# A change to a kernel

A Trainium2 kernel in raw Bass. Each change is traced through the code before it is run; then its result is given, and at the end why.

## The inputs

From the reference program:

~~~python
kernel_name = 'mk_early_fusion_d1_tok_img768_r4_4321bd'
~~~

The reference program's inputs, by name, type and shape:

~~~text
x: float32 [4, 3, 64, 64]
txt: float32 [4, 128, 192]
L0_tok_conv_w: float32 [192, 3, 4, 4]
L0_tok_conv_b: float32 [192]
L0_tok_k_w: float32 [96, 192]
L0_tok_k_b: float32 [96]
L0_tok_v_w: float32 [96, 192]
L0_tok_v_b: float32 [96]
L0_tok_q_w: float32 [96, 192]
L0_tok_q_b: float32 [96]
L0_tok_proj_w: float32 [192, 96]
L0_tok_proj_b: float32 [192]
L0_attn_Wqkv: float32 [192, 576]
L0_attn_bqkv: float32 [576]
L0_attn_Wb1: float32 [192, 128]
L0_attn_Wb2: float32 [128, 60]
L0_attn_temperature: float32 [1]
L0_attn_Wproj: float32 [192, 192]
L0_attn_bproj: float32 [192]
L0_attn_ln_w: float32 [192]
L0_attn_ln_b: float32 [192]
L0_attn_mn_w: float32 [16]
L0_attn_mn_b: float32 [16]
L0_ffn_router_w: float32 [8, 192]
L0_ffn_w1: float32 [8, 512, 192]
L0_ffn_w2: float32 [8, 192, 512]
~~~

## The kernel

This version passes the check below. Parts that the changes do not touch are left out, as marked.

~~~python
from contextlib import ExitStack
from math import log, prod
import concourse.bass as bass
from concourse import mybir
ALU = mybir.AluOpType
ACT = mybir.ActivationFunctionType
F32 = mybir.dt.float32
F16 = mybir.dt.float16
BF16 = mybir.dt.bfloat16
I32 = mybir.dt.int32
U32 = mybir.dt.uint32
AX_X = mybir.AxisListType.X
P = 128
# ... lines 14 to 17 left out
KD = 96
NP1 = 3 * 4 * 4 + 1
CT = 3
T = B * CT
IT = NI // P
H = 12
DH = D // H
SLOT = 4 * DH
# ... lines 26 to 28 left out
VS = 64.0
FS = 4.0
HIDDEN = -1e30
VE = DH + 1
R = 128
E = 8
FI = 512
MC = FI // P
NS = T * 2 + E - 1
NSP = NS + 1
LEAD = 7
STEP = 8
LAG = 2
assert (NS - LEAD) % STEP == 0
WIN = STEP + LAG
WINDOWS = [0] + list(range(LEAD - LAG, NS - LAG, STEP))
assert WIN * 3 < 32 and LEAD <= WIN
# ... lines 46 to 51 stand in the diff
W2L = W2H + MC * D
XW = W2L + MC * D
STG = 2048
EPS = 1e-5
PI = 3.141592653589793
RSQRT_MAGIC = float(0x5F3759DF)
NO_TOKEN = 100000.0
def build(nc, A, x2_dram, y_dram, out):
    with ExitStack() as ctx:
        def sb(name, shape, dt=F32):
            return ctx.enter_context(nc.sbuf_tensor(name, shape, dt))
        def sem(name):
            return ctx.enter_context(nc.semaphore(name))
        bank = [ctx.enter_context(nc.psum_tensor(f"bank{i}", [P, 512], F32)) for i in range(8)]
        def parts_of(name, *shapes):
            sizes = [prod(s[1:]) for s in shapes]
            whole = places.setdefault(name, sb(name, [P, max_words[name]]) if name not in places else None)
            views, at_ = [], 0
            for shape, n in zip(shapes, sizes):
                view = whole[0:shape[0], at_:at_ + n]
                names = "abc"[:len(shape) - 1]
                if len(names) > 1:
                    view = view.rearrange("p (" + " ".join(names) + ") -> p " + " ".join(names), **dict(zip(names, shape[1:])))
                views.append(view)
                at_ += n
            assert at_ <= max_words[name]
            return views
        places = {}
        max_words = {"first_place": 2 * CT * D, "second_place": 2 * CT * D, "fourth_place": 2 * D, "third_place": 2 * (D + 2 * D + 3 * R + D)}
        wtok, btok, pjt = parts_of("first_place", (DC, 2, 3 * KD), (1, 3 * KD), (KD, D))
        (o,) = parts_of("first_place", (P, 2, CT * H * DH))
        o = o.rearrange("p b (h e) -> p b h e", e=DH)
        (bias_half,) = parts_of("first_place", (1, 3 * D))
        bias_half = bias_half.bitcast(F16).rearrange("p (v n) -> p v n", v=2)
        bq, pr = parts_of("second_place", (1, 3 * D), (P, T, 4 * H))
        (x2,) = parts_of("second_place", (P, 2, CT * D))
# ... lines 88 to 95 stand in the diff
        (passed,) = parts_of("fourth_place", (1, NSP, E))
        ident = sb("ident", [P, P])
        ident16 = sb("ident16", [P, P], F16)
        ident_b = sb("ident_b", [P, P], BF16)
        hidden = sb("hidden", [P, P], BF16)
        before = sb("before", [P, P])
        ones = sb("ones", [P, P])
# ... lines 103 to 105 left out
        qT, kT = (qkT[:, i, :].bitcast(F16).rearrange("p (b n) -> p b n", b=2) for i in range(2))
# ... lines 107 to 113 left out
        at_half = sb("at_half", [P, 2, HG, G, P], F16)
# ... lines 115 to 125 left out
        w_half = sb("w_half", [P, 2, 2, 3 * D + R + E], F16)
# ... lines 127 to 141 left out
        xT = atm[:].rearrange("p i g l -> p (i g l)")[:, B * NI:B * NI + 4 * P].bitcast(F16).rearrange("p (b c n) -> p b c n", b=2, c=4)
        qk = sb("qk", [P, T, 2 * H, 4, DH], F16)
# ... lines 144 to 149 left out
        v32 = sb("v32", [P, T * H, DH])
        vg = sb("vg", [P, T * H, 2, VE], F16)
        state = sb("state", [P, G * HG * VE])
        st_half = sb("st_half", [P, 2, 2, G * HG * VE], F16)
        den_sq = sb("den_sq", [P, 2, CT * H])
        den_eps = sb("den_eps", [P, 1])
        vmean = sb("vmean", [P, 2, H])
        oT = sb("oT", [DC + 1, CT, 2, P])
        xr = sb("xr", [P, 2 * CT, 2 * D], F16)
        wr = sb("wr", [DC, 2, E])
        std = sb("std", [P, T])
        r2 = sb("r2", [P, T])
# ... lines 162 to 187 stand in the diff
        pow8 = sb("pow8", [1, WIN])
        packf = sb("packf", [1, len(WINDOWS), WIN])
        packs = sb("packs", [1, len(WINDOWS), 2])
        packi = sb("packi", [1, len(WINDOWS), 2], I32)
        expert = sb("expert", [1, len(WINDOWS)], I32)
        imp = sb("imp", [P, E])
        gate = sb("gate", [P, 2, T])
        xg = carve(4 * D).bitcast(F16).rearrange("p (k c) -> p k c", k=4)
        xe = carve(3 * P).bitcast(F16).rearrange("p (k c) -> p k c", k=2)
        act32 = carve(2 * FI).rearrange("p (k c) -> p k c", k=2)
        acth = carve(FI).bitcast(F16).rearrange("p (k c) -> p k c", k=2)
        actl = carve(FI).bitcast(F16).rearrange("p (k c) -> p k c", k=2)
        actT = carve(2 * FI).bitcast(F16).rearrange("p (k v n) -> p k v n", k=2, v=2)
        ye = carve(4 * D).rearrange("p (k c) -> p k c", k=4)
# ... lines 202 to 206 left out
        s_pool_step = sem("pool_step")
# ... lines 208 to 223 left out
        s_step = sem("step")
# ... lines 225 to 293 left out
        s_x2_stored = [sem(f"x2_stored{i}") for i in range(2)]
        s_w_loaded = [sem(f"w_loaded{i}") for i in range(2 * T // CT)]
        s_w_high = sem("w_high")
        s_w_low = sem("w_low")
        s_iota_ready = sem("iota_ready")
        s_ls_ready = sem("ls_ready")
# ... lines 300 to 305 stand in the diff
        s_onehot_ready = sem("onehot_ready")
        s_cole_ready = sem("cole_ready")
        s_colb_ready = sem("colb_ready")
        s_imp_ready = sem("imp_ready")
        s_src_mm = sem("src_mm")
        s_rows_ready = sem("rows_ready")
# ... lines 312 to 354 left out
        def twice(t, n):
            return eb[:, t % 2, n * D:(n + 1) * D].rearrange("p (h e) -> p h e", e=DH).unsqueeze(2).broadcast_to([P, H, 2, DH])
# ... lines 357 to 365 left out
        def _(sp):
            for dst, src in ((cwb, A["cwb"]), (wtok, A["wtok"]), (btok, A["btok"]), (unit, A["unit"]), (pjt, A["pjt"]), (pjb, A["pjb"])):
                sp.dma_start(dst[:], src).then_inc(s_tok_loaded, 16)
# ... lines 369 to 382 left out
            for dst, src_ in ((wq[:, :, 0:3 * D + R], A["wq"]), (lnw[:], A["lnw"]), (lnb[:], A["lnb"]), (bq, A["bqkv"]),
                             (wb2[:], A["wb2"]), (wp[0:DC, :, 0:D], A["wp"]), (mnw[:], A["mnw"]), (mnb[:], A["mnb"]),
                             (bp[DC:DC + 1, :], A["bproj"]), (temp[:], A["temp"]), (wr[:], A["wr"])):
                sp.dma_start(dst, src_).then_inc(s_attn_loaded, 16)
# ... lines 387 to 404 left out
            for b in range(B):
                for k in range(2):
                    r0 = k * NTOK + b * CT * P
# ... lines 408 to 413 left out
        def _(pool):
            step = [0]
            def link(ins):
                step[0] += 1
                ins.then_inc(s_pool_step, 1)
                pool.wait_ge(s_pool_step, step[0])
            pool.memset(ident[:], 0.0).then_inc(s_pool_step, 1)
# ... lines 421 to 427 stand in the diff
            pool.wait_ge(s_pool_step, 7)
            for m in (ident, ident16, ident_b):
                pool.affine_select(out=m[:], in_=m[:], compare_op=ALU.not_equal, fill=1.0, base=0,
# ... lines 431 to 444 stand in the diff
            pool.tensor_tensor(w_half[:, 1, 0, :], wq[:, 0, :], w_half[:, 0, 0, :], ALU.subtract).then_inc(s_wqlow_ready, 1)
            pool.tensor_tensor(w_half[0:D - P, 1, 1, :], wq[0:D - P, 1, :], w_half[0:D - P, 0, 1, :], ALU.subtract).then_inc(s_wqlow_ready, 1)
            def x_low(t):
                pool.wait_ge(s_xhigh_ready, 2 * (t + 1))
                pool.tensor_tensor(xs[:, t % 2, P:2 * P], xn[:, t % 2, 0:P], xs[:, t % 2, 0:P], ALU.subtract).then_inc(s_xlow_ready, 1)
                pool.tensor_tensor(xs[:, t % 2, P + D:2 * D], xn[:, t % 2, P:D], xs[:, t % 2, 2 * P:P + D], ALU.subtract).then_inc(s_xlow_ready, 1)
            x_low(0)
            x_low(1)
            for t in range(T):
# ... lines 454 to 458 left out
                pool.tensor_tensor(half_of(t, 1, 1), twice(t, 1), half_of(t, 1, 0), ALU.subtract).then_inc(s_klow_ready, 1)
            def gated_values(b):
                w = slice(b * CT * H, (b + 1) * CT * H)
                g_ = gate1[:].rearrange("p t h -> p (t h)")[:, w]
                pool.tensor_tensor(v32[:, w, :], v32[:, w, :], g_.unsqueeze(2).broadcast_to([P, CT * H, DH]), ALU.mult).then_inc(s_gated, 1)
            def values_low(b):
                w = slice(b * CT * H, (b + 1) * CT * H)
                pool.wait_ge(s_vhigh_ready, b + 1)
                pool.tensor_tensor(vg[:, w, 1, 0:DH], v32[:, w, :], vg[:, w, 0, 0:DH], ALU.subtract).then_inc(s_vg_ready, 1)
            def rows_low(b):
                pool.wait_ge(s_xhi_ready, 2 * (b + 1))
                xrow, xf = xr[:, b % 2 * CT:(b % 2 + 1) * CT, :], x2[:, b % 2, :, :]
                pool.tensor_tensor(xrow[:, :, P:2 * P], xf[:, :, 0:P], xrow[:, :, 0:P], ALU.subtract).then_inc(s_xlo_ready, 1)
                pool.tensor_tensor(xrow[:, :, P + D:2 * D], xf[:, :, P:D], xrow[:, :, 2 * P:P + D], ALU.subtract).then_inc(s_xlo_ready, 1)
            def state_low(t):
                pool.wait_ge(s_sthigh_ready, st_count(t) + 1)
                pool.tensor_tensor(st_half[:, t % 2, 1, :], state[:], st_half[:, t % 2, 0, :], ALU.subtract).then_inc(s_state_ready, 1)
            def normed_heads(b):
                pool.wait_ge(s_rstd_ready, b + 1)
                pool.tensor_tensor(o[:, b % 2], o[:, b % 2], nwt[:, 1, :].unsqueeze(2).broadcast_to([P, CT * H, DH]), ALU.mult).then_inc(s_ohat_ready, 1)
# ... lines 479 to 495 left out
            for b in range(1, B):
                rows_low(b)
            def gather(i):
                if i >= 4:
                    pool.wait_ge(s_xe_mm, i - 3)
# ... lines 501 to 506 stand in the diff
            pool.wait_ge(s_rank_mm, 1)
# ... lines 508 to 514 stand in the diff
                if i + 4 < NSP:
                    gather(i + 4)
                if i >= 3:
                    scatter(i - 3)
        @block.tensor
        def _(pe):
# ... lines 521 to 588 left out
            for j in range(2):
                pe.matmul(bank[7][:, D:D + E], ones[0:DC, :], wr[:, j, :], start=(j == 0), stop=(j == 1))
# ... lines 591 to 620 left out
            def x_t(t):
# ... lines 622 to 626 left out
                ps = bank[t % 2][:, 0:3 * P // 2].bitcast(F16)
# ... lines 628 to 665 left out
            def heads_t(t):
# ... lines 667 to 670 left out
                for half, u, full, free in ((0, use0["tr", t], s_t0_full, s_t0_free), (1, use1["tr", t], s_t1_full, s_t1_free)):
                    if u:
                        pe.wait_ge(free, u)
                    for g in range(G):
                        h0 = half * H + g * HG
                        mm = pe.transpose(bank[half][:, 0:G * P // 2].bitcast(F16)[:, g * P:(g + 1) * P], qk[:, t, h0:h0 + HG].rearrange("p h s e -> p (h s e)"), ident16[:])
# ... lines 677 to 690 left out
            def masked_scores(t, half):
# ... lines 692 to 697 left out
                for i in range(HG):
                    pe.matmul(bank[2 + 2 * half + i][:, 0:GB * P].rearrange("p (g l) -> p g l", g=GB), ident_b[:], hidden[:].unsqueeze(1).broadcast_to([P, GB, P]),
# ... lines 700 to 815 left out
            pe.wait_ge(s_t1_free, len(use1))
            project_to(column(1, 0), oT[:, 2]).then_inc(s_last_proj, 1)
            def keep_busy(n):
                for _ in range(n):
                    pe.matmul(bank[6][:, 256:512], ident16[:], w_half[:, 0, 0, 0:256], start=False, stop=False, skip_group_check=True)
# ... lines 821 to 835 stand in the diff
            def rows_t(i, k, rnd, first=False):
                pe.wait_ge(s_gathered[k], 16 * (rnd + 1))
                if not first:
                    pe.wait_ge(s_xe_ready, i - 1)
                ps = bank[k % 2][:, 0:3 * P // 2].bitcast(F16)
# ... lines 841 to 857 left out
            def act_t(i, k, first=False):
# ... lines 859 to 863 left out
                for v, half in enumerate((acth, actl)):
                    ps = bank[6 + v][:, 0:FI // 2].bitcast(F16)
# ... lines 866 to 910 left out
        def _(act):
            def weights_high(n):
                w, high, _low = staged(n)
                act.wait_ge(s_w_loaded[n], 16 * (2 if jobs[n][0] == "w1b" else 1))
                act.activation(high, w, ACT.Copy, scale=WS).then_inc(s_w_high, 1)
            for dst, src_ in ((wq[0:DC, 0, 3 * D + R:], A["wr"][:, 0, :]), (wq[DC:P, 0, 3 * D + R:], A["wr"][0:P - DC, 1, :]),
                              (wq[0:D - P, 1, 3 * D + R:], A["wr"][P - DC:DC, 1, :]), (wq[D - P:P, 1, 3 * D + R:], A["wr"][P - DC:DC, 1, :])):
                act.dma_start(dst, src_).then_inc(s_wr_loaded, 16)
            act.wait_ge(s_setup_mm, 2)
            act.activation(wv, bank[2][0:NP1, 0:D], ACT.Copy).then_inc(s_wv_ready, 1)
            for i in range(2):
                act.wait_ge(s_g_mm, i + 1)
                act.activation(gsb[:, i * 512:(i + 1) * 512], bank[7][0:NP1, :], ACT.Copy).then_inc(s_g_ready, 1)
# ... lines 924 to 927 left out
            for i in range(B):
                act.wait_ge(s_vp_mm, i + 1)
                act.activation(vs[:, i * IT:(i + 1) * IT, :].rearrange("p a d -> p (a d)"), bank[5 + i % 2][:, 0:IT * D], ACT.Copy).then_inc(s_vp_ready, 1)
            def softmax(b):
# ... lines 932 to 934 left out
                for n in range(IT):
                    i = b * IT + n
                    act.activation(prob[:, b % 2, n, :], bank[b % 2][:, n * NI:(n + 1) * NI], ACT.Exp, bias=nbias[:, i:i + 1],
                                   scale=KD ** -0.5, accum_out=rsum[:, i:i + 1]).then_inc(s_prob_ready, 1)
            def himg(b):
                act.wait_ge(s_himg_mm, b + 1)
                act.wait_ge(s_rinv_ready, b + 1)
                for n in range(IT):
                    i = b * IT + n
                    act.activation(h[:, b * CT + n, :], bank[5 + b % 2][:, n * D:(n + 1) * D], ACT.Copy, scale=rinv[:, i:i + 1]).then_inc(s_himg_ready, 1)
# ... lines 945 to 947 left out
            for b in range(B):
# ... lines 949 to 951 left out
                if b == 1:
                    act.wait_ge(s_wq_ready, 5)
                    act.activation(w_half[:, 0, :, :], wq, ACT.Copy).then_inc(s_wqhigh_ready, 1)
                    act.wait_ge(s_bq_ready, 1)
                    act.activation(bias_half[:, 0, :], bq, ACT.Copy).then_inc(s_wqhigh_ready, 1)
            act.wait_ge(s_wpT_mm, 2)
            for j in range(2):
                act.activation(wpT[j][:, :, 0:DC + j], bank[7][0:DC, 2 * j * (DC + 1):2 * (j + 1) * (DC + 1)].rearrange("p (k n) -> p k n", k=2)[:, :, 0:DC + j],
                               ACT.Copy).then_inc(s_wpT_ready, 1)
            act.wait_ge(s_wpr_mm, 1)
            for j in range(2):
                act.activation(wp[0:DC + j, j, D:D + E], bank[7][0:DC + j, 400 + j * E:400 + (j + 1) * E], ACT.Copy).then_inc(s_wpr_ready, 1)
            def x_high(t):
# ... lines 965 to 967 left out
                act.activation(xs[:, t % 2, 0:P], xn[:, t % 2, 0:P], ACT.Copy).then_inc(s_xhigh_ready, 1)
                act.activation(xs[:, t % 2, 2 * P:P + D], xn[:, t % 2, P:D], ACT.Copy).then_inc(s_xhigh_ready, 1)
            x_high(0)
            x_high(1)
            for t in range(T + 2):
                if t < T:
# ... lines 974 to 977 left out
                    act.activation(eb[:, t % 2, :], bank[2 + t % 2][:, 0:2 * D], ACT.Exp, bias=ln_fs[:, 0:1], scale=1.0 / FS).then_inc(s_exp_ready, 1)
# ... lines 979 to 983 left out
                    act.activation(th[:, t % 2, :], bank[4 + t % 2][:, D:D + R], ACT.Tanh, scale=sh[:, t:t + 1]).then_inc(s_tanh_ready, 1)
                    act.activation(v32[:, t * H:(t + 1) * H, :], bank[4 + t % 2][:, 0:D].rearrange("p (h e) -> p h e", e=DH), ACT.Copy,
                                   scale=1.0 / VS).then_inc(s_v_ready, 1)
                if 1 <= t <= T:
# ... lines 988 to 990 left out
                    act.activation(g1T[:, (t - 1) % 2, :], bank[6][:, 0:P], ACT.Copy).then_inc(s_gT_ready, 1)
                if t >= 2:
                    act.wait_ge(s_pr_mm, t - 1)
                    act.activation(pr[:, t - 2, :], bank[7][:, 0:4 * H], ACT.Copy, scale=sh[:, t - 2:t - 1]).then_inc(s_pr_ready, 1)
                if t < T:
# ... lines 996 to 998 left out
                    for n in range(2):
                        act.activation(half_of(t, n, 0), twice(t, n), ACT.Copy).then_inc(s_fhigh_ready, 1)
            def heads_t(t):
# ... lines 1002 to 1006 left out
                act.activation(qT[:, t % 2, :], bank[0][:, 0:G * P // 2].bitcast(F16), ACT.Copy).then_inc(s_t0_free, 1)
                act.wait_ge(s_t1_full, use1["tr", t] + 1)
                act.activation(kT[:, t % 2, :], bank[1][:, 0:G * P // 2].bitcast(F16), ACT.Copy).then_inc(s_t1_free, 1)
            act.wait_ge(s_pr_ready, T)
            act.activation(ga[:], pr[:, :, 0:2 * H], ACT.Tanh, scale=0.5).then_inc(s_ga_ready, 1)
            act.activation(gb[:], pr[:, :, 2 * H:4 * H], ACT.Tanh).then_inc(s_ga_ready, 1)
            act.wait_ge(s_dph_ready, 1)
            act.activation(gd[:], gc[:], ACT.Sin, scale=PI / 4).then_inc(s_sin_ready, 1)
# ... lines 1015 to 1020 left out
            act.activation(gd[:], gc[:], ACT.Tanh, scale=0.25).then_inc(s_gate_tanh, 1)
            act.wait_ge(s_gate_tanh, 1)
            act.activation(gate1[:], gd[:], ACT.Tanh, scale=htemp[:, 0:1]).then_inc(s_gate_tanh, 1)
            for n in range(1, 4):
                scores_high(0, n)
            def values_high(b):
                act.wait_ge(s_gated, b + 1)
                act.activation(vg[:, b * CT * H:(b + 1) * CT * H, 0, 0:DH], v32[:, b * CT * H:(b + 1) * CT * H, :], ACT.Copy).then_inc(s_vhigh_ready, 1)
            def rows_high(b):
# ... lines 1030 to 1032 left out
                for t in range(b * CT, (b + 1) * CT):
                    act.activation(x2[:, b % 2, t % CT, :], h[:, t, :], ACT.Identity, bias=nwt[:, 4, t:t + 1], scale=r2[:, t:t + 1]).then_inc(s_x2_ready, 1)
# ... lines 1035 to 1038 left out
                act.activation(xrow[:, :, 0:P], xf[:, :, 0:P], ACT.Copy).then_inc(s_xhi_ready, 1)
                act.activation(xrow[:, :, 2 * P:P + D], xf[:, :, P:D], ACT.Copy).then_inc(s_xhi_ready, 1)
            def head_outputs(t):
# ... lines 1042 to 1045 left out
                act.activation(osq[:, t % 2], num[:, :, 0:DH], ACT.Square)
                act.activation(o[:, b % 2, c * H:(c + 1) * H, :], num[:, :, 0:DH], ACT.Copy)
                act.activation(den_sq[:, b % 2, c * H:(c + 1) * H], num[:, :, DH], ACT.Square, bias=den_eps[:, 0:1], scale=EPS ** 0.5).then_inc(s_o_ready, 1)
            def state_high(t):
                act.wait_ge(s_state32, st_count(t) + 1)
                act.activation(st_half[:, t % 2, 0, :], state[:], ACT.Copy).then_inc(s_sthigh_ready, 1)
# ... lines 1052 to 1054 left out
            for t in range(T + 1):
# ... lines 1056 to 1065 left out
                if 0 <= t - 4 < PT:
                    act.wait_ge(s_t0_full, use0["o", t - 4] + 1)
                    act.activation(oT[0:DC, (t - 4) % 2, :, :].rearrange("p c n -> p (c n)"), bank[0][0:DC, 0:2 * P], ACT.Copy).then_inc(s_t0_free, 1)
# ... lines 1069 to 1077 left out
            for i, w in ((0, 4 * P), (1, 2 * P)):
                act.wait_ge(s_last_oT_mm, i + 1)
                act.activation(oT[0:DC, 2 * i:2 * i + w // (2 * P), :, :].rearrange("p b c n -> p (b c n)"), bank[2 + i][0:DC, 0:w], ACT.Copy).then_inc(s_last_oT, 1)
            for b in range(1, B):
                rows_high(b)
            act.wait_ge(s_ls_ready, 1)
# ... lines 1084 to 1091 stand in the diff
                    act.wait_ge(s_low_ready, i - 1)
                    act.wait_ge(s_actT_mm, i - 1)
                act.activation(act32[:, k, :], bank[2 + k][:, :], ACT.Silu, scale=1.0 / WS).then_inc(s_act_ready, 1)
                act.activation(acth[:, k, :], bank[2 + k][:, :], ACT.Silu, scale=1.0 / WS).then_inc(s_high_ready, 1)
            def high_t(i, k, first=False):
                act.wait_ge(s_actT_mm, i + 1)
                if not first:
                    act.wait_ge(s_down_mm, i - 1)
                act.activation(actT[:, k, 0, :], bank[6][:, 0:FI // 2].bitcast(F16), ACT.Copy).then_inc(s_actT_high, 1)
# ... lines 1101 to 1110 left out
            for b in range(B):
                act.wait_ge(s_y_loaded[0][b], 16)
                for t in range(b * CT, (b + 1) * CT):
                    act.activation(yt[0][:, t, :], yt[0][:, t, :], ACT.Copy, scale=gate[:, 0, t:t + 1]).then_inc(s_first_scaled, 1)
        @block.vector
        def _(dve):
            step = [0]
            def link(ins):
                step[0] += 1
                ins.then_inc(s_step, 1)
                dve.wait_ge(s_step, step[0])
            def after(ins):
                step[0] += 1
                ins.then_inc(s_step, 1)
                return step[0]
            def rsqrt_steps(y, a, w, ready=None, sq=None):
                sq = nwt[:, 5, 0:w] if sq is None else sq
                yi = y.bitcast(I32)
                n = after(dve.tensor_scalar(yi, a.bitcast(I32), 1, None, ALU.logical_shift_right))
                yield
                dve.wait_ge(s_step, n)
                n = after(dve.tensor_scalar(yi, yi, -1.0, RSQRT_MAGIC, ALU.mult, ALU.add))
                for i in range(3):
                    yield
                    dve.wait_ge(s_step, n)
                    n = after(dve.tensor_tensor(sq, y, y, ALU.mult))
                    yield
                    dve.wait_ge(s_step, n)
                    n = after(dve.scalar_tensor_tensor(out=sq, in0=sq, scalar=-0.5, in1=a, op0=ALU.mult, op1=ALU.mult))
                    yield
                    dve.wait_ge(s_step, n)
# ... lines 1142 to 1144 left out
                    n = after(dve.scalar_tensor_tensor(out=y, in0=sq, scalar=1.5, in1=y, op0=ALU.add, op1=ALU.mult))
                yield
                dve.wait_ge(s_step, n)
            dve.memset(ones[:], 1.0).then_inc(s_ones_ready, 1)
# ... lines 1149 to 1151 left out
            link(dve.memset(vg[:, :, 0, DH:VE], 1.0))
            link(dve.memset(vg[:, :, 1, DH:VE], 0.0))
# ... lines 1154 to 1158 left out
            def weights_low(n, halves=(0, 1)):
                dve.wait_ge(s_w_high, n + 1)
                for half in halves:
                    w, high, low = staged(n, half)
                    ins = dve.scalar_tensor_tensor(out=low, in0=w, scalar=WS, in1=high, op0=ALU.mult, op1=ALU.subtract)
# ... lines 1164 to 1173 left out
            def centred(values, mean, ready):
                heads = values.rearrange("p (h e) -> p h e", e=DH)
                link(dve.tensor_reduce(mean, heads, AX_X, ALU.add))
                dve.scalar_tensor_tensor(out=heads, in0=mean.unsqueeze(2).broadcast_to([values.shape[0], H, DH]), scalar=-1.0 / DH,
                                         in1=heads, op0=ALU.mult, op1=ALU.add).then_inc(ready, 1)
            def biases():
# ... lines 1180 to 1183 left out
                n = after(dve.tensor_tensor(bq[:, 0:512], bank[4][0:1, 0:512], bq[:, 0:512], ALU.add))
                n = after(dve.tensor_tensor(bq[:, 512:3 * D], bank[7][0:1, 0:3 * D - 512], bq[:, 512:3 * D], ALU.add))
                dve.wait_ge(s_step, n)
                for w, scale in ((slice(0, 2 * D), FS), (slice(2 * D, 3 * D), VS)):
                    n = after(dve.tensor_scalar(bq[:, w], bq[:, w], scale, None, ALU.mult))
                n = after(dve.tensor_scalar(htemp[:], temp[:], 0.1, 2.0, ALU.max, ALU.min))
                dve.wait_ge(s_step, n)
                centred(bq[:, 2 * D:3 * D], vmean[0:1, 0, :], s_bq_ready)
                dve.wait_ge(s_wr_loaded, 16 * 4)
                sums = bank[7][:, D:D + E].unsqueeze(1).broadcast_to([P, 2, E])
                wrows = wq[:, :, 3 * D + R:]
                n = after(dve.scalar_tensor_tensor(out=wrows, in0=sums, scalar=-1.0 / D, in1=wrows, op0=ALU.mult, op1=ALU.add))
                dve.scalar_tensor_tensor(out=wr[:], in0=sums[0:DC], scalar=-1.0 / D, in1=wr[:], op0=ALU.mult, op1=ALU.add).then_inc(s_wr_ready, 1)
                dve.wait_ge(s_step, n)
                dve.tensor_scalar(wrows, wrows, RS, None, ALU.mult).then_inc(s_wq_ready, 1)
                n = after(dve.tensor_scalar(htemp[:], htemp[:], 0.5, None, ALU.mult))
            def weight_scales():
                for c in range(2):
                    n = after(dve.tensor_scalar(wq[:, c, 2 * D:3 * D], wq[:, c, 2 * D:3 * D], lnw[:, c:c + 1], VS, ALU.mult, ALU.mult))
                    dve.tensor_scalar(wq[:, c, 0:2 * D], wq[:, c, 0:2 * D], lnw[:, c:c + 1], FS, ALU.mult, ALU.mult).then_inc(s_wq_ready, 1)
                    dve.tensor_scalar(wp[0:DC, c, 0:D], wp[0:DC, c, 0:D], mnw[:, 0:1], None, ALU.mult).then_inc(s_wp_ready, 1)
                    dve.wait_ge(s_step, n)
                    centred(wq[:, c, 2 * D:3 * D], vmean[:, c, :], s_wq_ready)
            def moments(t, src):
                link(dve.bn_stats(stat[:, t, :], src))
# ... lines 1209 to 1269 left out
            def queries_low(t):
                dve.wait_ge(s_fhigh_ready, 2 * t + 1)
                dve.tensor_tensor(half_of(t, 0, 1), twice(t, 0), half_of(t, 0, 0), ALU.subtract).then_inc(s_qlow_ready, 1)
# ... lines 1273 to 1291 left out
            for i, full, free in ((0, s_t0_full, s_t0_free), (1, s_t1_full, s_t1_free)):
                dve.wait_ge(full, 1)
                dve.tensor_copy(qkT[:, i, :].bitcast(F16)[:, 0:G * P], bank[i][:, 0:G * P // 2].bitcast(F16)).then_inc(free, 1)
            def scores_low(t, n):
                i, g0 = n % 2, n // 2 * GB
                dve.wait_ge(s_athigh_ready, 4 * t + n + 1)
                dve.scalar_tensor_tensor(out=at_half[:, 1, i, g0:g0 + GB, :], in0=bank[2 + n][:, 0:GB * P].rearrange("p (g l) -> p g l", g=GB), scalar=0.0,
                                         in1=at_half[:, 0, i, g0:g0 + GB, :], op0=ALU.max, op1=ALU.subtract).then_inc(s_atlow_ready, 1)
            dve.wait_ge(s_ga_ready, 2)
            dve.tensor_tensor(gc[:], gb[:, :, 0:H], gb[:, :, H:2 * H], ALU.subtract).then_inc(s_dph_ready, 1)
# ... lines 1302 to 1313 left out
            dve.tensor_tensor(v32[:, first, :], v32[:, first, :], gate1[:].rearrange("p t h -> p (t h)")[:, first].unsqueeze(2).broadcast_to([P, CT * H, DH]),
                              ALU.mult).then_inc(s_gated, 1)
            def second_norm(b0, b1):
# ... lines 1317 to 1319 left out
                n = after(dve.tensor_scalar(va, mv[:, ts, 1], EPS, None, ALU.add))
                yield
                dve.wait_ge(s_step, n)
                yield from rsqrt_steps(r, va, n_, sq=nwt[:, 2, T:T + n_])
                dve.scalar_tensor_tensor(out=nm, in0=mv[:, ts, 0], scalar=-1.0, in1=r, op0=ALU.mult, op1=ALU.mult).then_inc(s_r2_ready, 1)
            def head_var(t):
                b, c = divmod(t, CT)
                dve.wait_ge(s_o_ready, t + 1)
                dve.tensor_reduce(nwt[:, 3 * (b % 2), c * H:(c + 1) * H], osq[:, t % 2], AX_X, ALU.add).then_inc(s_var_ready, 1)
            def head_norm(b, c0=0, c1=CT):
# ... lines 1330 to 1333 left out
                n = after(dve.scalar_tensor_tensor(out=va, in0=va, scalar=1.0 / DH, in1=den_sq[:, b % 2, w], op0=ALU.mult, op1=ALU.add))
                yield
                dve.wait_ge(s_step, n)
                if b < B - 1:
                    if b:
                        dve.wait_ge(s_ohat_ready, b)
                    for _ in rsqrt_steps(r, va, CT * H, s_rstd_ready):
                        yield
# ... lines 1342 to 1344 left out
                yield from rsqrt_steps(r, va, (c1 - c0) * H)
                dve.tensor_tensor(ob, ob, r.unsqueeze(2).broadcast_to([P, (c1 - c0) * H, DH]), ALU.mult).then_inc(s_ohat_ready, 1)
            def tile_sum(tt):
# ... lines 1348 to 1350 left out
                yield
                dve.wait_ge(s_t1_free, u + 1)
                n = after(dve.bn_stats(stat[:, tt, :], h[:, tt, :]))
                yield
                dve.wait_ge(s_step, n)
                n = after(dve.bn_aggr(mv[:, tt, :], stat[:, tt, :]))
                yield
                dve.wait_ge(s_step, n)
# ... lines 1359 to 1373 left out
            dve.tensor_tensor(vg[:, first, 1, 0:DH], v32[:, first, :], vg[:, first, 0, 0:DH], ALU.subtract).then_inc(s_vg_ready, 1)
# ... lines 1375 to 1378 left out
            def pair_sum():
                ts = slice(PT - 2, PT)
                dve.wait_ge(s_pair_proj, 1)
                n = after(dve.tensor_tensor(hr[:, ts, :], bank[5][:, 0:2 * (D + E)].rearrange("p (t d) -> p t d", t=2), hr[:, ts, :], ALU.add))
                yield
                dve.wait_ge(s_step, n)
                for t in range(PT - 2, PT):
                    n = after(dve.bn_stats(stat[:, t, :], h[:, t, :]))
                    yield
                dve.wait_ge(s_step, n)
                for t in range(PT - 2, PT):
                    n = after(dve.bn_aggr(mv[:, t, :], stat[:, t, :]))
                yield
                dve.wait_ge(s_step, n)
            chain = iter(())
            for t in range(T):
# ... lines 1395 to 1414 left out
                        scores_low(t + 1, n)
                        go_on(chain)
                if t >= 5:
                    together(tile_sum(t - 5), chain)
                if t != T - 2:
# ... lines 1420 to 1425 stand in the diff
                    dve.wait_ge(s_step, n_const)
                    link(dve.memset(keep[:, :, 0:1], 0.0))
            def bt(v, n=E):
                return v.unsqueeze(2).broadcast_to([P, T, n])
            def be(v):
                return v.unsqueeze(1).broadcast_to([P, T, E])
            def pair_rows():
                yield from pair_sum()
                yield from second_norm(1, B - 1)
# ... lines 1435 to 1439 left out
            n_last = after(dve.tensor_tensor(hr[:, PT:T - 1, :], bank[4][:, 0:2 * width].rearrange("p (t d) -> p t d", t=2), hr[:, PT:T - 1, :], ALU.add))
            go_on(rows)
            dve.wait_ge(s_step, n_last)
# ... lines 1443 to 1449 left out
            def first_of(eq, dst):
                n = after(dve.tensor_tensor(eq, eq, be(iota_e[:]), ALU.mult))
                yield
                dve.wait_ge(s_step, n)
                n = after(dve.tensor_reduce(mx, eq, AX_X, ALU.min))
                yield
                dve.wait_ge(s_step, n)
                n = after(dve.tensor_tensor(dst, be(iota_e[:]), bt(mx), ALU.is_equal))
                yield
                dve.wait_ge(s_step, n)
            def selection():
                n = after(dve.tensor_reduce(mx, raw, AX_X, ALU.max))
                yield
                dve.wait_ge(s_step, n)
                n = after(dve.tensor_tensor(ls, raw, bt(mx), ALU.subtract))
                yield
                dve.wait_ge(s_step, n)
                n = after(dve.tensor_scalar(tmp, ls, 0.0, None, ALU.is_equal))
                yield
                dve.wait_ge(s_step, n)
                yield from first_of(tmp, sel[:, 0, :, :])
                n = after(dve.scalar_tensor_tensor(out=pb, in0=sel[:, 0, :, :], scalar=-1e30, in1=ls, op0=ALU.mult, op1=ALU.add))
                yield
                dve.wait_ge(s_step, n)
                n = after(dve.tensor_reduce(mx, pb, AX_X, ALU.max))
                yield
                dve.wait_ge(s_step, n)
                n = after(dve.tensor_tensor(tmp, pb, bt(mx), ALU.is_equal))
# ... lines 1478 to 1484 stand in the diff
                dve.wait_ge(s_step, n)
                for t in range(PT, T):
                    n = after(dve.bn_aggr(mv[:, t, :], stat[:, t, :]))
                yield
                dve.wait_ge(s_step, n)
                yield from second_norm(B - 1, B)
            chain = last_rows()
            together(selection(), chain)
# ... lines 1493 to 1540 stand in the diff
            link(ins)
            link(dve.tensor_reduce(packs[:], packf[:].rearrange("p n (a k) -> p n a k", a=2), AX_X, ALU.add))
            link(dve.tensor_copy(packi[:], packs[:]))
            link(dve.tensor_scalar(packi[:, :, 1], packi[:, :, 1], 3 * WIN // 2, None, ALU.logical_shift_left))
            dve.tensor_tensor(expert[:], packi[:, :, 0], packi[:, :, 1], ALU.bitwise_or).then_inc(s_expert_ready, 1)
            dve.wait_ge(s_ex_ready, 1)
            link(dve.tensor_reduce(z, ex, AX_X, ALU.add))
            link(dve.reciprocal(rs, z))
            dve.tensor_tensor(pb, ex, bt(rs), ALU.mult).then_inc(s_pb_ready, 1)
            def rows_t(i, k, first=False):
# ... lines 1551 to 1553 left out
                dve.tensor_copy(xe[:, k, :], bank[k][:, 0:3 * P // 2].bitcast(F16)).then_inc(s_xe_ready, 1)
            def low(i, k, first=False):
# ... lines 1556 to 1558 left out
                dve.tensor_tensor(actl[:, k, :], act32[:, k, :], acth[:, k, :], ALU.subtract).then_inc(s_low_ready, 1)
            def low_t(i, k, first=False):
# ... lines 1561 to 1563 left out
                dve.tensor_copy(actT[:, k, 1, :], bank[7][:, 0:FI // 2].bitcast(F16)).then_inc(s_actT_low, 1)
# ... lines 1565 to 1595 left out
            for k, ek, bk in ((0, e1, b1), (1, e2, b2)):
                link(dve.tensor_tensor(ls, sel[:, k, :, :], ex, ALU.mult))
                link(dve.tensor_reduce(ek, ls, AX_X, ALU.add))
                link(dve.tensor_tensor(ls, sel[:, k, :, :], be(imp[:]), ALU.mult))
                link(dve.tensor_reduce(bk, ls, AX_X, ALU.add))
# ... lines 1601 to 1615 left out
def kernel(**inputs):
# ... lines 1617 to 1627 left out
    lay = {
        "xp1": np.concatenate([x, np.ones((1, B * NI), f32)], 0),
# ... lines 1630 to 1642 left out
        "mnw": np.tile(a["L0_attn_mn_w"], DC // DH)[:, None],
        "mnb": np.tile(a["L0_attn_mn_b"], DC // DH)[:, None],
        "bproj": a["L0_attn_bproj"][None],
        "temp": np.broadcast_to(a["L0_attn_temperature"][None], (P, 1)),
# ... lines 1647 to 1654 left out
    x2_dram = nc.dram_tensor("x2_rows", (NTOK, 2 * D), F16, kind="Internal").ap()
    y_dram = nc.dram_tensor("y_rows", (2 * NTOK, D), F32, kind="Internal").ap()
# ... lines 1657 to 1660 left out
~~~

## The check

Each version is built for the chip and then run in the instruction-level simulator with its race detector on. The run must end, and the outputs must be finite and agree with the reference within bounds. A version can fail by a data race, a semaphore race, a deadlock, NaN or inf, wrong values, a read of memory that it has not written, or a refusal by the build. The simulator fills memory that was never written with NaN and refuses most reads of bytes that still belong to an earlier tile.

## Change 1, to the kernel above

~~~diff
--- before.py
+++ after.py
@@ -46,6 +46,8 @@
 NTOK = T * P
 WS = 256.0
 RS = 64.0
+WHOLE = 2.0 ** 23
+HALF = 0.5 - 0.5 / P
 W1H, W1L = 0, FI
 W1BH, W1BL = 2 * FI, 3 * FI
 W2H = 4 * FI
@@ -88,8 +90,8 @@
         x2 = x2.rearrange("p b (c d) -> p b c d", d=D)
         xn, eb, th, g1, g1T, xs = parts_of("third_place", (P, 2, D), (P, 2, 2 * D), (P, 2, R), (P, 2, R), (P, 2, P), (P, 2 * D))
         xs = xs.bitcast(F16).rearrange("p (b n) -> p b n", b=2)
-        osq, keep, ls, ex, pb, tmp, selsum, tot, inc, sel2 = parts_of(
-            "third_place", (P, 2, H * DH), (P, E, T), (P, T, E), (P, T, E), (P, T, E), (P, T, E), (P, T, E), (P, E, T), (P, E, T), (P, 2 * T * E))
+        osq, keep, ls, ex, pb, tmp, selsum, inc, sel2 = parts_of(
+            "third_place", (P, 2, H * DH), (P, E, T), (P, T, E), (P, T, E), (P, T, E), (P, T, E), (P, E, T), (P, E, T), (P, 2 * T * E))
         osq = osq.rearrange("p v (h e) -> p v h e", e=DH)
         sel2 = sel2.rearrange("p (k t e) -> p k t e", k=2, e=E)
         wv, pjb = parts_of("fourth_place", (NP1, D), (1, D))
@@ -162,26 +164,26 @@
         wx = sb("wx", [P, E * XW], F16)
         by_expert = wx[:].rearrange("p (e c) -> p e c", c=XW)
         iota_e = sb("iota_e", [P, E])
-        iota_p = sb("iota_p", [P, P])
+        iota_s = sb("iota_s", [P, NSP], F16)
         iota_p16 = sb("iota_p16", [P, P], F16)
-        row1 = sb("row1", [P, 1])
-        choice1 = sb("choice1", [P, 2 * T])
+        token1 = sb("token1", [P, 2, T], F16)
         sel = sb("sel", [P, 2, T, E])
         small = sb("small", [P, 10, T])
-        cnt = sb("cnt", [P, 4, E])
-        cnti = sb("cnti", [P, E], I32)
+        cnt = sb("cnt", [P, 2, E])
+        places_to = sb("places_to", [P, 1 + E])
         slot = sb("slot", [P, 2, T])
-        sloti = sb("sloti", [P, 3, 2 * T], I32)
         slotf = sb("slotf", [P, 2, 2 * T])
+        tiles = sb("tiles", [P, 2 * T], F16)
+        within = sb("within", [P, 2 * T], F16)
         late = qk[:].rearrange("p t h s e -> p (t h s e)").bitcast(F32)
         at = [0]
         def carve(words):
             at[0] += words
             return late[:, at[0] - words:at[0]]
         cola = carve(T * P).bitcast(F16).rearrange("p (n c) -> p n c", c=P)
-        cole = carve(2 * T * NSP).rearrange("p (n c) -> p n c", c=NSP)
-        colb = carve(2 * T * NSP).bitcast(F16).rearrange("p (n v c) -> p n v c", v=2, c=NSP)
-        src = sb("src", [P, 4, NSP])
+        cole = carve(T * NSP).bitcast(F16).rearrange("p (n c) -> p n c", c=NSP)
+        colb = carve(T * NSP).bitcast(F16).rearrange("p (n c) -> p n c", c=NSP)
+        src = sb("src", [P, 5, NSP])
         dst_row = sb("dst_row", [P, NSP], U32)
         tok_row = sb("tok_row", [P, NSP], U32)
         expf = sb("expf", [1, NSP])
@@ -300,6 +302,7 @@
         s_ex_ready = sem("ex_ready")
         s_pb_ready = sem("pb_ready")
         s_sel_ready = sem("sel_ready")
+        s_sums_ready = sem("sums_ready")
         s_rank_mm = sem("rank_mm")
         s_imp_mm = sem("imp_mm")
         s_slot_ready = sem("slot_ready")
@@ -421,7 +424,7 @@
             pool.memset(ident16[:], 0.0).then_inc(s_pool_step, 1)
             pool.memset(ident_b[:], 0.0).then_inc(s_pool_step, 1)
             pool.memset(hidden[:], HIDDEN).then_inc(s_pool_step, 1)
-            pool.memset(before[:], 1.0).then_inc(s_pool_step, 1)
+            pool.memset(before[:], 0.0).then_inc(s_pool_step, 1)
             pool.memset(headmask[:], 1.0).then_inc(s_pool_step, 1)
             pool.memset(ln_fs[:], log(FS)).then_inc(s_pool_step, 1)
             step[0] = 7
@@ -431,14 +434,14 @@
                                    pattern=[[-1, P]], channel_multiplier=1).then_inc(s_const_ready, 1)
             pool.affine_select(out=hidden[:], in_=hidden[:], compare_op=ALU.is_ge, fill=0.0, base=-1,
                                pattern=[[-1, P]], channel_multiplier=1).then_inc(s_const_ready, 1)
-            pool.affine_select(out=before[:], in_=before[:], compare_op=ALU.is_ge, fill=0.0, base=-1,
+            pool.affine_select(out=before[:], in_=before[:], compare_op=ALU.is_ge, fill=-1.0, base=-1,
                                pattern=[[1, P]], channel_multiplier=-1).then_inc(s_const_ready, 1)
             link(pool.affine_select(out=headmask[:], in_=headmask[:], compare_op=ALU.is_ge, fill=0.0, base=0,
                                     pattern=[[0, G], [-SLOT, HG], [0, VE]], channel_multiplier=1))
             pool.affine_select(out=headmask[:], in_=headmask[:], compare_op=ALU.is_ge, fill=0.0, base=SLOT - 1,
                                pattern=[[0, G], [SLOT, HG], [0, VE]], channel_multiplier=-1).then_inc(s_const_ready, 1)
-            for dst, pattern, base, mul in ((iota_e, [[1, E]], -E, 0), (iota_p, [[1, P]], 0, 0), (iota_p16, [[1, P]], 0, 0),
-                                            (row1, [[0, 1]], 1, 1), (choice1, [[1, 2 * T]], 1, 0)):
+            for dst, pattern, base, mul in ((iota_e, [[1, E]], -E, 0), (iota_s, [[1, NSP]], 0, 0), (iota_p16, [[1, P]], 0, 0),
+                                            (token1[:, 0, :], [[P, T]], 1, 1), (token1[:, 1, :], [[-P, T]], -1, -1)):
                 pool.iota(dst[:], pattern, base=base, channel_multiplier=mul, allow_small_or_imprecise_dtypes=True).then_inc(s_iota_ready, 1)
             pool.wait_ge(s_wqhigh_ready, 2)
             pool.tensor_tensor(bias_half[:, 1, :], bq, bias_half[:, 0, :], ALU.subtract).then_inc(s_biaslow_ready, 1)
@@ -501,6 +504,8 @@
                 pool.indirect_dma_start(xg[:, i % 4, :], None, x2_dram, bass.IndirectOffsetOnAxis(ap=tok_row[:, i:i + 1], axis=0),
                                         bounds_check=NTOK - 1, oob_is_err=False).then_inc(s_gathered[i % 4], 16)
             def scatter(i):
+                if i == 0:
+                    pool.wait_ge(s_rows_ready, 2)
                 pool.wait_ge(s_y_ready, i + 1)
                 pool.indirect_dma_start(y_dram, bass.IndirectOffsetOnAxis(ap=dst_row[:, i:i + 1], axis=0), ye[:, i % 4, :], None,
                                         bounds_check=2 * NTOK - 1, oob_is_err=False).then_inc(s_scattered[i % 4], 16)
@@ -508,7 +513,7 @@
             pool.wait_ge(s_xg_clear, 1)
             for k in range(2):
                 pool.wait_ge(s_x2_stored[k], 16 * B // 2)
-            pool.wait_ge(s_rows_ready, 2)
+            pool.wait_ge(s_rows_ready, 1)
             for i in range(4):
                 gather(i)
             for i in range(NS + 3):
@@ -821,15 +826,17 @@
             keep_busy(40)
             pe.wait_ge(s_sel_ready, 1)
             pe.wait_ge(s_ones_ready, 1)
-            mv_ = selsum.rearrange("p t e -> p (t e)")
-            pe.matmul(bank[0][:, 0:T * E], before[:], mv_, start=True, stop=True)
-            pe.matmul(bank[0][:, T * E:2 * T * E], ones[:], mv_, start=True, stop=True).then_inc(s_rank_mm, 1)
+            ranks = bank[0][:, 0:T * E]
+            pe.matmul(ranks, before[:], selsum.rearrange("p e t -> p (e t)"), start=True, stop=False)
+            pe.wait_ge(s_sums_ready, 1)
+            pe.matmul(bank[3][:, 0:E], ones[:], inc[:, :, T - 1], start=True, stop=True)
+            pe.matmul(ranks, ones[:], inc.rearrange("p e t -> p (e t)"), start=False, stop=True).then_inc(s_rank_mm, 1)
             keep_busy(50)
-            pe.wait_ge(s_colb_ready, 2)
+            pe.wait_ge(s_colb_ready, 1)
             for n in range(2 * T):
                 if n % E == 0:
                     pe.wait_ge(s_onehot_ready, n // E + 1)
-                mm = pe.matmul(bank[2][:, 0:2 * NSP], cola[:, n, :], colb[:, n, :, :].rearrange("p v j -> p (v j)"), start=(n == 0), stop=(n == 2 * T - 1))
+                mm = pe.matmul(bank[2][:, 0:NSP], cola[:, n, :], colb[:, n, :], start=(n == 0), stop=(n == 2 * T - 1))
             mm.then_inc(s_src_mm, 1)
             pe.wait_ge(s_pb_ready, 1)
             pe.matmul(bank[5][:, 0:T * E], ones[:], pb.rearrange("p t e -> p (t e)"), start=True, stop=True).then_inc(s_imp_mm, 1)
@@ -1084,8 +1091,6 @@
             act.activation(ex, ex, ACT.Exp).then_inc(s_ex_ready, 1)
             act.wait_ge(s_rank_mm, 1)
             act.activation(xg.rearrange("p k (a n) -> p (k a) n", n=P), ident16[:].unsqueeze(1).broadcast_to([P, 4 * 2 * D // P, P]), ACT.Copy, scale=0.0).then_inc(s_xg_clear, 1)
-            act.wait_ge(s_cole_ready, 1)
-            act.activation(colb[:, :, 0, :], cole, ACT.Copy, scale=row1[:, 0:1]).then_inc(s_colb_ready, 1)
             def silu(i, k, first=False):
                 act.wait_ge(s_up_mm, i + 1)
                 if not first:
@@ -1420,6 +1425,7 @@
                     finish(chain)
                 if t == 1:
                     dve.memset(keep, 1.0)
+                    dve.memset(places_to[:, 0:1], 0.0)
                     dve.wait_ge(s_iota_ready, 5)
                     for k in range(WIN // 2):
                         n_const = after(dve.memset(pow8[:].rearrange("p (a k) -> p a k", a=2)[:, :, k], float(8 ** k)))
@@ -1478,7 +1484,11 @@
                 yield
                 dve.wait_ge(s_step, n)
                 yield from first_of(tmp, sel[:, 1, :, :])
-                dve.tensor_tensor(selsum, sel[:, 0, :, :], sel[:, 1, :, :], ALU.add).then_inc(s_sel_ready, 1)
+                dve.tensor_tensor(selsum.rearrange("p e t -> p t e"), sel[:, 0, :, :], sel[:, 1, :, :], ALU.add).then_inc(s_sel_ready, 1)
+                yield
+                dve.wait_ge(s_sel_ready, 1)
+                dve.tensor_tensor_scan(inc.rearrange("p e t -> p (e t)"), keep.rearrange("p e t -> p (e t)"), selsum.rearrange("p e t -> p (e t)"),
+                                       0.0, ALU.mult, ALU.add).then_inc(s_sums_ready, 1)
             def last_rows():
                 n = after(dve.bn_stats(stat[:, T - 1, :], h[:, T - 1, :]))
                 yield
@@ -1493,48 +1503,42 @@
             finish(chain)
             dve.tensor_tensor(ex, ls, bt(r2[:]), ALU.mult).then_inc(s_ls_ready, 1)
             dve.wait_ge(s_rank_mm, 1)
-            link(dve.tensor_copy(tot, bank[0][:, T * E:2 * T * E].rearrange("p (t e) -> p e t", e=E)))
-            flat = lambda v: v.rearrange("p e t -> p (e t)")
-            link(dve.tensor_tensor_scan(flat(inc), flat(keep), flat(tot), 0.0, ALU.mult, ALU.add))
-            n_tiles = after(dve.tensor_scalar(cnti[:], inc[:, :, T - 1], float(P - 1), None, ALU.add))
-            n_before = after(dve.tensor_tensor(tot, inc, tot, ALU.subtract))
-            dve.wait_ge(s_step, n_tiles)
-            n_tiles = after(dve.tensor_scalar(cnti[:], cnti[:], 7, None, ALU.logical_shift_right))
-            dve.wait_ge(s_step, n_before)
-            n_before = after(dve.tensor_tensor(tmp, bank[0][:, 0:T * E].rearrange("p (t e) -> p t e", e=E), tot.rearrange("p e t -> p t e"), ALU.add))
-            dve.wait_ge(s_step, n_tiles)
-            link(dve.tensor_copy(cnt[:, 0, :], cnti[:]))
-            link(dve.tensor_tensor_scan(cnt[:, 1, :], ones[:, 0:E], cnt[:, 0, :], 0.0, ALU.mult, ALU.add))
-            link(dve.tensor_tensor(cnt[:, 2, :], cnt[:, 1, :], cnt[:, 0, :], ALU.subtract))
-            link(dve.scalar_tensor_tensor(out=tmp, in0=be(cnt[:, 2, :]), scalar=float(P), in1=tmp, op0=ALU.mult, op1=ALU.add))
+            counts = bank[3][:, 0:E]
+            link(dve.tensor_scalar(cnt[:, 0, :], counts, 1.0 / P, (P - 1.0) / P - HALF, ALU.mult, ALU.add))
+            link(dve.tensor_scalar(cnt[:, 1, :], cnt[:, 0, :], WHOLE, -WHOLE, ALU.add, ALU.add))
+            link(dve.tensor_tensor_scan(places_to[:, 1:1 + E], ones[:, 0:E], cnt[:, 1, :], 0.0, ALU.mult, ALU.add))
+            link(dve.scalar_tensor_tensor(out=tmp, in0=be(places_to[:, 0:E]), scalar=float(P), in1=bank[0][:, 0:T * E].rearrange("p (e t) -> p t e", t=T), op0=ALU.mult, op1=ALU.add))
             both = [P, 2, T, E]
             link(dve.tensor_tensor(sel2, sel[:], tmp.unsqueeze(1).broadcast_to(both), ALU.mult))
             link(dve.tensor_reduce(slot[:], sel2, AX_X, ALU.add))
-            link(dve.tensor_copy(sloti[:, 0, :], slot[:].rearrange("p k t -> p (k t)")))
-            dve.tensor_scalar(sloti[:, 1, :], sloti[:, 0, :], 7, None, ALU.logical_shift_right)
-            link(dve.tensor_scalar(sloti[:, 2, :], sloti[:, 0, :], P - 1, None, ALU.bitwise_and))
-            dve.tensor_copy(slotf[:], sloti[:, 1:3, :]).then_inc(s_slot_ready, 1)
+            slots = slot[:].rearrange("p k t -> p (k t)")
+            link(dve.tensor_scalar(slotf[:, 0, :], slots, 1.0 / P, -HALF, ALU.mult, ALU.add))
+            dve.tensor_scalar(tiles[:], slotf[:, 0, :], WHOLE, -WHOLE, ALU.add, ALU.add).then_inc(s_slot_ready, 1)
             dve.wait_ge(s_slot_ready, 1)
-            dve.tensor_tensor(cole, iota_p[:, 0:NSP].unsqueeze(1).broadcast_to([P, 2 * T, NSP]),
-                              slotf[:, 0, :].unsqueeze(2).broadcast_to([P, 2 * T, NSP]), ALU.is_equal).then_inc(s_cole_ready, 1)
+            dve.scalar_tensor_tensor(out=within[:], in0=tiles[:], scalar=-float(P), in1=slots, op0=ALU.mult, op1=ALU.add).then_inc(s_slot_ready, 1)
+            dve.tensor_tensor(cole, iota_s[:].unsqueeze(1).broadcast_to([P, 2 * T, NSP]),
+                              tiles[:].unsqueeze(2).broadcast_to([P, 2 * T, NSP]), ALU.is_equal).then_inc(s_cole_ready, 1)
+            dve.wait_ge(s_slot_ready, 2)
             for n in range(2 * T // E):
                 dve.tensor_tensor(cola[:, n * E:(n + 1) * E, :], iota_p16[:].unsqueeze(1).broadcast_to([P, E, P]),
-                                  slotf[:, 1, n * E:(n + 1) * E].unsqueeze(2).broadcast_to([P, E, P]), ALU.is_equal).then_inc(s_onehot_ready, 1)
+                                  within[:, n * E:(n + 1) * E].unsqueeze(2).broadcast_to([P, E, P]), ALU.is_equal).then_inc(s_onehot_ready, 1)
                 if n == 0:
                     dve.wait_ge(s_cole_ready, 1)
-                    dve.tensor_tensor(colb[:, :, 1, :], cole, choice1[:].unsqueeze(2).broadcast_to([P, 2 * T, NSP]), ALU.mult).then_inc(s_colb_ready, 1)
-            link(dve.tensor_tensor(passed, cnt[0:1, 1, :].unsqueeze(1).broadcast_to([1, NSP, E]),
-                                   iota_p[0:1, 0:NSP].unsqueeze(2).broadcast_to([1, NSP, E]), ALU.is_le))
+                    dve.tensor_tensor(colb, cole, token1[:].rearrange("p k t -> p (k t)").unsqueeze(2).broadcast_to([P, 2 * T, NSP]), ALU.mult).then_inc(s_colb_ready, 1)
+            link(dve.tensor_tensor(passed, places_to[0:1, 1:1 + E].unsqueeze(1).broadcast_to([1, NSP, E]),
+                                   iota_s[0:1, :].unsqueeze(2).broadcast_to([1, NSP, E]), ALU.is_le))
             link(dve.tensor_reduce(expf[:], passed, AX_X, ALU.add))
             dve.wait_ge(s_src_mm, 1)
-            link(dve.tensor_copy(src[:, 0:2, :].rearrange("p v j -> p (v j)"), bank[2][:, 0:2 * NSP]))
-            link(dve.scalar_tensor_tensor(out=src[:, 2, :], in0=src[:, 1, :], scalar=float(P), in1=src[:, 0, :], op0=ALU.mult, op1=ALU.add))
-            link(dve.tensor_scalar(src[:, 3, :], src[:, 0, :], 0.0, NO_TOKEN, ALU.is_equal, ALU.mult))
-            link(dve.tensor_tensor(src[:, 2, :], src[:, 2, :], src[:, 3, :], ALU.add))
-            dve.tensor_scalar(dst_row[:], src[:, 2, :], -float(P + 1), None, ALU.add).then_inc(s_rows_ready, 1)
-            link(dve.tensor_scalar(src[:, 3, :], src[:, 2, :], float(NTOK + P + 1), -float(NTOK), ALU.is_ge, ALU.mult))
-            link(dve.tensor_tensor(src[:, 3, :], src[:, 3, :], src[:, 2, :], ALU.add))
-            dve.tensor_scalar(tok_row[:], src[:, 3, :], -float(P + 1), None, ALU.add).then_inc(s_rows_ready, 1)
+            token = src[:, 4, :]
+            link(dve.tensor_copy(token, bank[2][:, 0:NSP]))
+            n_token = after(dve.scalar_tensor_tensor(out=src[:, 1, :], in0=token, scalar=-1.0, in1=token, op0=ALU.mult, op1=ALU.max))
+            n_token = after(dve.tensor_scalar(src[:, 0, :], token, 0.0, NO_TOKEN, ALU.is_equal, ALU.mult))
+            dve.tensor_scalar(src[:, 2, :], token, 0.0, float(NTOK), ALU.is_lt, ALU.mult)
+            dve.wait_ge(s_step, n_token)
+            dve.scalar_tensor_tensor(out=tok_row[:], in0=src[:, 1, :], scalar=-1.0, in1=src[:, 0, :], op0=ALU.add, op1=ALU.add).then_inc(s_rows_ready, 1)
+            n_token = after(dve.scalar_tensor_tensor(out=src[:, 3, :], in0=src[:, 1, :], scalar=-1.0, in1=src[:, 0, :], op0=ALU.add, op1=ALU.add))
+            dve.wait_ge(s_step, n_token)
+            dve.tensor_tensor(dst_row[:], src[:, 3, :], src[:, 2, :], ALU.add).then_inc(s_rows_ready, 1)
             link(dve.tensor_scalar(expf[:], expf[:], float(E - 1), None, ALU.min))
             for n, i in enumerate(WINDOWS):
                 ins = dve.tensor_tensor(packf[:, n, :], expf[:, i:i + WIN], pow8[:], ALU.mult)
~~~

### Trace

1. The diff, hunk by hunk.
 - Constants: `WHOLE = 2**23`, `HALF = 0.5 - 0.5/P`.
 - `third_place`: `tot` goes, `selsum` becomes (P,E,T).
 - Buffers: `iota_s` F16, `token1` F16 [P,2,T], `cnt` [P,2,E], `places_to` [P,1+E], `tiles` and `within` F16; `cole` F16, `colb` without halves, `src` [P,5,NSP].
 - Semaphore `s_sums_ready`.
 - Pool: `before` becomes 0/-1; new iotas; `s_rows_ready` waits split 1 and 2.
 - PE: ranks accumulate in bank 0, counts go to bank 3, `s_colb_ready` wait is 1, source matmul writes NSP columns of bank 2.
 - ACT: the `colb` copy goes.
 - DVE: memset of `places_to[:, 0:1]`, scan moved before the rank matmul, rounding by `WHOLE` in place of integer shifts, signed tokens.

2. Sizes. `pr` is (P,T,4*H) in a place of 2\*CT\*D words. H = 12, and D = 192 fits the banks (IT\*D in one bank, DH = 16). So 48\*T must be at most 1152 - 576 = 576, and T is at most 12. `(NS - LEAD) % STEP == 0` needs 2T divisible by 8, and T = 3B, hence T = 12, B = 4, NTOK = 1536, NS = 31, NSP = 32. `third_place` holds 2304 words; the new list takes 384 + 7\*96 + 192 = 1248, nine names for nine shapes. `cole` needs 24\*32 = 768 halves, which are T\*NSP = 384 words. Sizes close.

3. Does F16 hold the tokens? `token1[:, 0, :]` is 128t + p + 1, at most 1536, below 2048, so exact; the second half is the negative. The product with 0/1 and the fp32 accumulation are exact. Five iotas still raise `s_iota_ready` to 5.

4. Ranks. `before` keeps 0 where -1 + j - p >= 0 and takes -1 elsewhere. The first matmul gives minus the picks at partitions p >= j of this tile. `ones` times `inc` adds all picks through this tile. The sum is all earlier tiles plus partitions p < j: an exclusive rank, starting at 0. `start=True` then `start=False` on the same bank 0 columns forms one group; the matmul between them clears bits only in bank 3, per the Trainium skill on PSUM zero regions. Closed.

5. Bank 3 ownership. An earlier ACT reader is `bank[2 + i]` with i = 1 into `oT`, slot 2. `project_to(column(1, 0), oT[:, 2])` consumes that slot before `s_last_proj`, and the selection follows it on PE. The wait inside that stretch is left out, but the projection needs the data. The DVE reads `counts` after `s_rank_mm`, incremented by the later matmul; the skill's TensorE page says matmuls complete in program order. A later bank 3 write by the expert loop depends on gathered rows, made by DVE after `counts`. Closed.

6. Scan. `selsum` increments `s_sel_ready`, DVE waits for 1, and the scan writes `inc` and increments `s_sums_ready`, for which PE waits. `keep` was set at t == 1 with a linked memset of its first column. `places_to[:, 0:1]` was written by the same t == 1 block, many linked steps earlier. `inc` had older tenants of `third_place` (`eb`), whose readers belong to the projection phase. Closed.

7. Counts rounding. `cnt[:, 0]` = c/128 + 127/128 - 0.49609375. For c = 0 this is 0.49609375; 2^23 + 0.496 rounds to 2^23, giving 0. For c = 1 it is 0.50390625, giving 1. For c = 128 it is 1.49609375, giving 1. All arguments are positive, so the sum is at or above 2^23, where fp32 spacing is 1. The scan and `places_to[:, 0:E]` give exclusive starts, the first being 0. Closed.

8. Slots rounding: `slotf[:, 0, :]` = slot/128 - 0.49609375, then `tiles` = (x + WHOLE) - WHOLE. Is the argument also never negative?
 - slot 128: 0.50390625, sum rounds to 2^23 + 1, tile 1. Right.
 - slot 200: 1.0664, tile 1. Right.
 - slot 127: 0.49609375, tile 0. Right.
 - slot 0: -0.49609375. The sum lies below 2^23, where fp32 spacing is 0.5. Its neighbours are 2^23 - 0.5 and 2^23; the nearer is 2^23 - 0.5. Subtracting gives -0.5, not 0.
 - slot 31: 0.2421875 - 0.49609375 = -0.25390625, nearer to -0.5 again.
 - slot 32: -0.24609375, rounds to 0.
 The skill gives fp32 compute for VectorE. So slots 0 to 31 get `tiles` = -0.5, which F16 stores exactly.

9. Are slots 0 to 31 populated? Step 4 makes the first rank 0 and step 7 makes the first nonempty expert's start 0. With 3072 choices over 8 experts, at least one expert has picks and the first nonempty one starts at 0; an ordinary draw fills all 32 slots.

10. Following it. `cole` compares `iota_s` (0..31) with -0.5: no column matches, so `colb` is 0 in every column for those choices. `within` becomes slot + 64, harmless since the row is zero. Bank 2 therefore has 0 at rows 0..31 of column 0. `src[:, 0]` gives NO_TOKEN, and `tok_row` and `dst_row` are 99999, beyond both `bounds_check` values. Gather and scatter skip these rows. The 32 choices never reach `y_dram`.

11. Consequence. `y_dram` is an `Internal` DRAM tensor of 2\*NTOK rows, and the printed writer is `scatter`. The tail waits `s_y_loaded` and scales `yt[0]` by `gate`. The 32 rows were never written and hold NaN fill; NaN times a gate stays NaN and reaches the output. The y loads and any prefill of `y_dram` are left out; the printed lines show none.

12. Remaining places. `tok_row` = |token| - 1 + NO_TOKEN\*(token == 0); `dst_row` adds NTOK for negative tokens: the old numbering for all other slots. `src[:, 2, :]` carries no increment, but the next DVE instruction does and is waited on before `dst_row`; the engine queue is strict FIFO. `src[:, 0]` and `src[:, 1]` are waited for by `n_token` before both readers. The pool waits 1 before gathers, and 2 before the first scatter. The removed ACT copy takes its increment with it, and PE now waits for 1. `before` and the iota operands are legal forms, and every PSUM operand is read by DVE only, one per instruction. Closed.

13. Weighing. No ordering, space or build fault turned up. The rounding in step 8 is certain on every schedule: the first 32 slots lose their tokens. The forecast is non-finite values from the unwritten `y_dram` rows; plain wrong values would follow only if a left-out line filled them.

Verdict before the run: it produces NaN or inf (chance of passing: 5 in 100).

### Result

The version produced NaN or inf.

~~~text
NonfiniteError: y_rows has 4224 nan elements, 5.729166666666666%
~~~

## Trying a fix

Step 8 found this: `tiles` becomes -0.5 for slots 0 to 31, whose rows `scatter` skips. The message's 4224 NaN elements of `y_rows` are 22 rows of D = 192, and 5.729 percent makes the read 384 rows, CT * P. `WHOLE` must keep slightly negative sums where fp32 spacing is 1.

~~~diff
--- before.py
+++ after.py
@@ -47,5 +47,5 @@
 WS = 256.0
 RS = 64.0
-WHOLE = 2.0 ** 23
+WHOLE = 1.5 * 2.0 ** 23
 HALF = 0.5 - 0.5 / P
 W1H, W1L = 0, FI
~~~

With `WHOLE` at 12582912 every sum lies between 2^23 and 2^24, so slot 0 gives tile 0 and slot 127 still gives 0, slot 128 gives 1. No argument is a tie, and the counts round as before. The constant is exact in fp32, and no buffer or semaphore changes. The risk left is a wrong value that the NaN rows hid; the recount of ranks, signed tokens and bounds finds none, so a pass is likely. Chance of passing: 93 in 100.

The patched version passed the check.

The run confirms that with `WHOLE = 1.5 * 2.0 ** 23` the outputs pass; it was not run on a chip. The patch cures the fault and gives up no part of the change. "`WHOLE` must keep" is too strong: the `slotf` and `tiles` lines could instead add 1 before the rounding and subtract `WHOLE + 1.0` after it, which no run tested.

## Why change 1 failed

The deciding rule is fp32 spacing: 0.5 just below 2^23 and 1 from there to 2^24. The Trainium skill's VectorE page gives fp32 compute for that engine. Before the change the tile number came from `sloti`, an integer copy of a slot never below 0, shifted right by 7, so no argument could be negative. A chip would be harmed too (not run): the rows are skipped there as well, and the gate would scale whatever `y_dram` held.

The trace in hindsight. The forecast before the run was right. Step 8 decided it, and its three small slots 0, 31 and 32 recount correctly; steps 9 to 11 carry the loss to unwritten rows.

Step 12 is false in "the next DVE instruction does and is waited on before `dst_row`". The next one writes `tok_row` and increments `s_rows_ready`, on which the DVE does not wait in those lines. The one after it, writing `src[:, 3, :]`, carries the awaited `s_step`.

Steps 5 and 11 rested partly on left-out lines. The first result settles the doubt in step 11: nothing prefilled all of those rows. The check stopped at `y_rows` itself, before any gated output. The patched version's pass bears out the rounding as the fault.

To carry over. Where integer shifts are replaced by adding and subtracting a large fp32 constant, run the smallest argument by hand: if it is negative, 2^23 leaves the sum where spacing is 0.5, while 1.5 * 2^23 keeps it where spacing is 1, as long as the argument is smaller than 2^22 in size.
